# A change to a kernel

A Trainium2 kernel in raw Bass. Each change is traced through the code before it is run; then its result is given, and at the end why.

## The inputs

From the reference program:

~~~python
kernel_name = 'mk_adaln_ffn_d1_seqx_r2_eb3615'
_drawn_inputs = setup_inputs
def setup_inputs(seed: int=0):
    np.random.seed(seed)
    _w = jnp.asarray
    def _rec_inputs():
        import jax
        import jax.numpy as jnp
        _rk = jax.random.key(seed)
        x = -0.0003929 + 0.9999 * jax.random.normal(jax.random.fold_in(_rk, 1), (4, 1024, 512), jnp.float32)
        _lenS = 1024 - jax.random.randint(jax.random.fold_in(_rk, 7), (4,), 0, max(1, 1024 // 4) + 1, jnp.int32)
        _lenS2 = 1024 - jax.random.randint(jax.random.fold_in(_rk, 8), (4,), 0, max(1, 1024 // 4) + 1, jnp.int32)
        itok_B_0_63 = jax.random.randint(jax.random.fold_in(_rk, 11), (4,), 0, 64, jnp.int32)
        return (x, itok_B_0_63)
    x, itok_B_0_63 = _rec_inputs()
    def _L0_cond_setup():
        import jax, jax.numpy as jnp
        import numpy as np
        NUM_CATEGORIES = 64
        INPUT_DIM = 512
        HIDDEN_DIM = 512
        B = 128
        S = 64
        key = jax.random.key(seed)
        kx, kc, kw = jax.random.split(key, 3)
        x = jax.random.normal(kx, (B, S, INPUT_DIM), dtype=jnp.float32)
        cat_ids = jax.random.randint(kc, (B,), 0, NUM_CATEGORIES, dtype=jnp.int32)
        W = 0.02 * jax.random.normal(kw, (NUM_CATEGORIES, INPUT_DIM, HIDDEN_DIM), dtype=jnp.float32)
        b = jnp.zeros((NUM_CATEGORIES, HIDDEN_DIM), dtype=jnp.float32)
        return {'x': x, 'cat_ids': cat_ids, 'W': W, 'b': b}
    _L0_cond_all = _L0_cond_setup()
    _L0_cond_in = {k: v for k, v in _L0_cond_all.items() if k in ('W', 'b')}
    del _L0_cond_all
    def _L0_ffn_setup():
        import math
        import jax, jax.numpy as jnp
        import numpy as np
        B, S, D, F, E = (8, 1024, 512, 2048, 8)
        CAPACITY_FACTOR = 1.0
        key = jax.random.key(seed)
        k1, k2, k3, k4 = jax.random.split(key, 4)
        x = jax.random.normal(k1, (B, S, D), dtype=jnp.float32)
        Wr = jax.random.normal(k2, (D, E), dtype=jnp.float32) * (1.0 / math.sqrt(D))
        W1 = jax.random.normal(k3, (E, D, F), dtype=jnp.float32) * (1.0 / math.sqrt(D))
        W2 = jax.random.normal(k4, (E, F, D), dtype=jnp.float32) * (1.0 / math.sqrt(F))
        return {'x': x, 'Wr': Wr, 'W1': W1, 'W2': W2}
    _L0_ffn_all = _L0_ffn_setup()
    _L0_ffn_in = {k: v for k, v in _L0_ffn_all.items() if k in ('Wr', 'W1', 'W2')}
    del _L0_ffn_all
    return {'x': x, 'itok_B_0_63': itok_B_0_63, 'L0_cond_W': _L0_cond_in['W'], 'L0_cond_b': _L0_cond_in['b'], 'L0_ffn_Wr': _L0_ffn_in['Wr'], 'L0_ffn_W1': _L0_ffn_in['W1'], 'L0_ffn_W2': _L0_ffn_in['W2']}
def setup_inputs(seed=0):
    import zlib
    import numpy as np
    out = dict(_drawn_inputs(seed))
    spreads = {'L0_cond_b': (0.0, 0.1)}
    factors = {}
    for name, (base, spread) in spreads.items():
        noise = np.random.default_rng([zlib.crc32(name.encode()), seed]).standard_normal(out[name].shape)
        drawn = base * np.exp(spread * noise) if base else spread * noise
        out[name] = jnp.asarray(drawn.astype(out[name].dtype))
    for name, factor in factors.items():
        out[name] = (out[name] * factor).astype(out[name].dtype)
    return out
~~~

## The kernel

This version passes the check below. Parts that the changes do not touch are left out, as marked.

~~~python
import concourse.bass as bass
from concourse import mybir
from contextlib import ExitStack
def moe_kernel(nc, x, x_t, cat, cond_w, cond_wt, cond_b, w_r, w_1, w_2, out, h_rows):
    f32, f32r = mybir.dt.float32, mybir.dt.float32r
    bf16, f16, u32 = mybir.dt.bfloat16, mybir.dt.float16, mybir.dt.uint32
    ALU = mybir.AluOpType
    ACTF = mybir.ActivationFunctionType
    AX = mybir.AxisListType
    P = 128
    TOKENS, D = x.shape
    E = w_r.shape[1]
    F = w_1.shape[2]
    CATS = cond_w.shape[0]
    BATCH = cat.shape[1]
    CAP = TOKENS // E
    DK = D // P
    CH = 512
    TPC = CH // P
    NCH = TOKENS // CH
    NT = TOKENS // P
    CPB = NCH // BATCH
    SB = CAP // P
    FT = F // P
# ... lines 25 to 37 stand in the diff
    Q = 6
    SKIP = 2 * TOKENS
    ctx = ExitStack()
    with ctx:
        def sb(name, shape, dt):
            return ctx.enter_context(nc.sbuf_tensor(name, shape, dt))
        def sem(name):
            return ctx.enter_context(nc.semaphore(name))
        stage = sb("stage", [P, 4, DK, CH], f32)
        w1s = sb("w1_split", [P, 2, 2, DK, CH], f32r)
        w2s = sb("w2_split", [P, 2, 2, DK, CH], f32r)
        xts = sb("xt_split", [P, 4, 2, DK, CH], f32r)
# ... lines 50 to 84 stand in the diff
        tok_all = sb("tok_all", [P, E, SB], u32)
        put_all = sb("put_all", [P, E, SB], u32)
        p_low = sb("p_low", [P, E, SB], f32)
        p_all = sb("p_all", [P, E, SB], f32)
        p_cur = sb("p_cur", [P, SB], f32)
        y_ps = ctx.enter_context(nc.psum_tensor("y_ps", [P, SB, D], f32))
        acc_ps = ctx.enter_context(nc.psum_tensor("acc_ps", [P, 2, CH], f32))
# ... lines 92 to 101 stand in the diff
        s_brow = [sem(f"bias_rows{b}_loaded") for b in range(BATCH)]
        s_x0 = [sem(f"first_xt_block{k}") for k in range(DK)]
# ... lines 104 to 111 stand in the diff
        s_wlo = sem("cond_lo_done")
        s_lt = sem("logits_t_done")
        s_ltc = sem("logits_t_copied")
        s_lg = sem("logits_done")
        s_diff = sem("diff_done")
        s_exp = sem("exp_done")
        s_oh = sem("onehot_done")
        s_rank = sem("rank_done")
        s_sel = sem("select_done")
        s_tab = sem("table_step_done")
# ... lines 122 to 139 left out
        s_hg = [sem(f"h_gathered{n}") for n in range(SB)]
# ... lines 141 to 150 left out
        def _(sp):
            def load_w1(e, q, slot):
                sp.dma_start(stage[:, slot, :, :],
                             w1_v[:, bass.ds(e, 1), :, q * CH:(q + 1) * CH].rearrange("p o k f -> p (o k) f")
                             ).then_inc(s_stage[slot], 16)
            def load_w2(n, slot):
                sp.dma_start(stage[:, 2 + slot, :, :],
                             w2_v[:, bass.ds(n, 1), :, :].rearrange("p o k d -> p (o k) d")
                             ).then_inc(s_stage[2 + slot], 16)
            sp.dma_start(cat_sb[0:1, :], cat).then_inc(s_cat, 16)
            sp.wait_ge(s_cat, 16)
            cats = [sp.value_load(cat_sb[0:1, b:b + 1], min_val=0, max_val=CATS - 1) for b in range(BATCH)]
            def cond_view(b):
                return cond_w[bass.ds(cats[b], 1), :, :].rearrange("o (k p) h -> p (o k) h", p=P)
            for k in range(DK):
                sp.dma_start(stage[:, 1, k, :], cond_view(0)[:, k, :]).then_inc(s_w0[k], 16)
            def load_cond_wt(b):
                sp.dma_start(stage[:, 0, :, :], cond_wt[bass.ds(cats[b], 1), :, :].rearrange(
                    "o (p k) d -> p (o k) d", p=P)).then_inc(s_stage[0], 16)
            def load_xt(c):
                sp.dma_start(stage[:, 2 + c % 2, :, :], xt_v[:, :, c * CH:(c + 1) * CH]
                             ).then_inc(s_stage[2 + c % 2], 16)
            def copy_x(b):
                n = TOKENS // BATCH
                sp.dma_start(out[b * n:(b + 1) * n, :], x[b * n:(b + 1) * n, :]).then_inc(s_keep, 16)
            load_xt(1)
            def load_bias_rows(b):
                sp.dma_start(b_rows[:, b, :], cond_b[bass.ds(cats[b], 1), :].to_broadcast([P, D])
                             ).then_inc(s_brow[b], 16)
# ... lines 180 to 207 stand in the diff
                sp.wait_ge(s_accf, TPC * (NCH - 1) + t + 1)
                sp.dma_start(h_v[:, NCH - 1, t, :], rows[:, (NCH - 1) % 2, t, :]).then_inc(s_hlast, 16)
            def load_later(e, q):
                later = q + 2
                sp.wait_ge(s_w1lo, e * (2 * QN) + 2 * (q + 1))
                load_w1(e + later // QN, later % QN, q % 2)
                sp.wait_ge(s_w2lo, e * (2 * QN) + 2 * (q + 1))
                load_w2(e * QN + later, q % 2)
            for s in range(SB):
                sp.wait_ge(s_hg[s], 16)
            with sp.Fori(0, E - 1) as e:
                for q in range(QN):
                    load_later(e, q)
            for q in range(QN - 2):
                load_later(E - 1, q)
            sp.wait_ge(s_w1lo, 2 * (E * QN - 1))
            sp.sem_inc(s_stage[0], 16)
            sp.wait_ge(s_w2lo, 2 * (E * QN - 1))
            sp.sem_inc(s_stage[2], 16)
        @block.gpsimd
# ... lines 228 to 234 stand in the diff
            nc.gpsimd.memset(count[:, 0, :], 0.0).then_inc(s_mask, 1)
            pool.wait_ge(s_mask, 6)
            nc.gpsimd.affine_select(out=ident[:, :], in_=ident[:, :], compare_op=ALU.not_equal, fill=1.0,
                                    base=0, pattern=[[-1, P]], channel_multiplier=1).then_inc(s_mask, 1)
            nc.gpsimd.affine_select(out=before[:, :], in_=before[:, :], compare_op=ALU.is_gt, fill=0.0,
# ... lines 240 to 246 stand in the diff
            nc.gpsimd.iota(payload[:, :, 1], pattern=[[0, NT]], base=0, channel_multiplier=1,
                           allow_small_or_imprecise_dtypes=True).then_inc(s_mask, 1)
            for c in range(NCH - 1):
                pool.wait_ge(s_accf, TPC * (c + 1))
                pool.dma_start(h_v[:, c, :, :], rows[:, c % 2, :, :]).then_inc(s_hst[c % 2], 16)
            def gather(which, source, e, done):
                for s in range(SB):
# ... lines 254 to 258 left out
            pool.wait_ge(s_hst[0], 16 * (NCH // 2))
            pool.wait_ge(s_hst[1], 16 * (NCH // 2 - 1))
            pool.wait_ge(s_hlast, 16 * TPC)
            gather(0, h_rows, 0, s_hg)
            gather(1, x, 0, [s_xg] * SB)
            pool.wait_ge(s_tp, DK)
            gather(0, h_rows, 1, s_hg)
            pool.wait_ge(s_keep, 16 * BATCH)
            for e in range(E):
                for s in range(SB):
# ... lines 269 to 273 left out
                for s in range(SB):
                    pool.wait_ge(s_y, SB * e + s + 2)
                    pool.indirect_dma_start(
                        out=out, out_offset=bass.IndirectOffsetOnAxis(ap=put_all[:, e, s:s + 1], axis=0),
                        in_=rows[:, 1, s, :], in_offset=None,
                        bounds_check=TOKENS - 1, oob_is_err=False).then_inc(s_put, 16)
                pool.wait_ge(s_put, 16 * SB * (e + 1))
                if e + 1 < E:
# ... lines 282 to 297 stand in the diff
                else:
                    act.wait_ge(s_stage[1], 16 * b)
                if b >= 2:
# ... lines 301 to 316 stand in the diff
                nc.scalar.activation(w1s[:, slot, HI, ks, :], stage[:, slot, ks, :], ACTF.Copy
                                     ).then_inc(s_w1hi, 1)
            def split_w2(half, stage_count, slot):
                act.wait_ge(s_stage[2 + slot], stage_count)
                ks = slice(2 * half, 2 * half + 2)
                nc.scalar.activation(w2s[:, slot, HI, ks, :], stage[:, 2 + slot, ks, :], ACTF.Copy
                                     ).then_inc(s_w2hi, 1)
# ... lines 324 to 341 stand in the diff
                    exps(CHOOSE.index(n))
                if n in SPLIT_W1:
                    split_w1(SPLIT_W1.index(n), 16 * (A_LOADS[0] + 1), 0)
                if n in SPLIT_W2:
                    split_w2(SPLIT_W2.index(n), 16 * (A_LOADS[2] + 1), 0)
            def split_xe(n, par, k, bank):
                act.wait_ge(s_tp, n + 1)
                nc.scalar.activation(xts[:, par, HI, k, :], bank, ACTF.Copy).then_inc(s_xehi, 1)
            for k in range(DK):
                split_xe(k, 0, k, y_ps[:, k, :])
            with act.Fori(0, E // 2) as pair:
                for par in range(2):
                    for j in range(FT):
                        q, m = j // QF, j % QF
                        tile = pair * (2 * FT) + par * FT + j
                        act.wait_ge(s_acc, NT + 1 + tile)
                        nc.scalar.activation(hts[:, j % 2, HI, :], acc_ps[:, j % 2, :], ACTF.Relu
                                             ).then_inc(s_hhi, 1)
                        slot = (q + 1) % 2
                        full = pair * (16 * QN) + 16 * ((par * QN + q + 1) // 2 + 1)
                        if m < 2:
                            split_w1(m, full + 16 * A_LOADS[slot], slot)
                        else:
                            split_w2(m - 2, full + 16 * A_LOADS[2 + slot], slot)
                        if FT // 2 - 2 <= j < FT // 2 - 2 + DK:
                            k = j - (FT // 2 - 2)
                            split_xe(pair * (2 * DK) + (par + 1) * DK + k, 1 - par, k, tp_ps[:, k % 2, :])
        @block.vector
        def _(dve):
            chained = [0]
            def then(ins):
# ... lines 373 to 394 stand in the diff
                    dve.wait_ge(s_hst[c % 2], 16 * (c // 2))
                dve.wait_ge(s_acc, n + 1)
                if n % (TPC * CPB) == 0:
                    dve.wait_ge(s_brow[c // CPB], 16)
# ... lines 399 to 448 stand in the diff
                dve.wait_ge(s_w1hi, count)
                ks = slice(2 * half, 2 * half + 2)
                nc.vector.tensor_tensor(w1s[:, slot, LO, ks, :], stage[:, slot, ks, :],
                                        w1s[:, slot, HI, ks, :].bitcast(f32), ALU.subtract).then_inc(s_w1lo, 1)
            def split_w2(half, count, slot):
                dve.wait_ge(s_w2hi, count)
                ks = slice(2 * half, 2 * half + 2)
                nc.vector.tensor_tensor(w2s[:, slot, LO, ks, :], stage[:, 2 + slot, ks, :],
# ... lines 457 to 463 stand in the diff
                                                    table[:, :, :, 1].rearrange(by_e), ALU.mult, ALU.add))
                then(nc.vector.tensor_copy(tok_all[:, :, :], tok_f[:, :, :]))
                then(nc.vector.tensor_scalar(hole[:, :, :], table[:, :, :, 2].rearrange(by_e), -float(SKIP),
                                             float(SKIP), ALU.mult, ALU.add))
                then(nc.vector.tensor_tensor(put_all[:, :, :], tok_f[:, :, :], hole[:, :, :], ALU.add))
                then(nc.vector.tensor_tensor(p_low[:, :, :], table[:, :, :, 4].rearrange(by_e),
# ... lines 470 to 487 stand in the diff
                            split_cond(b, k)
                if n in CHOOSE:
# ... lines 490 to 497 stand in the diff
                    split_w2(SPLIT_W2.index(n), SPLIT_W2.index(n) + 1, 0)
                if n == FILL[-1] + 1:
                    make_tables()
            def split_xe(n, par, k, bank):
                dve.wait_ge(s_xehi, n + 1)
                nc.vector.tensor_tensor(xts[:, par, LO, k, :], bank,
                                        xts[:, par, HI, k, :].bitcast(f32), ALU.subtract).then_inc(s_xelo, 1)
            for k in range(DK):
                split_xe(k, 0, k, y_ps[:, k, :])
            dve.wait_ge(s_idx, 1)
            dve.sem_inc(s_y, 1)
            with dve.Fori(0, E // 2) as pair:
                for par in range(2):
                    e = pair * 2 + par
                    for j in range(FT):
                        q, m = j // QF, j % QF
                        tile = pair * (2 * FT) + par * FT + j
                        dve.wait_ge(s_hhi, tile + 1)
                        nc.vector.scalar_tensor_tensor(hts[:, j % 2, LO, :], acc_ps[:, j % 2, :], 0.0,
                                                       hts[:, j % 2, HI, :].bitcast(f32), ALU.max, ALU.subtract
                                                       ).then_inc(s_accf, 1)
                        slot = (q + 1) % 2
                        halves = pair * (4 * QN) + 2 * (par * QN + q + 1)
                        if m < 2:
                            split_w1(m, halves + m + 1, slot)
                        else:
                            split_w2(m - 2, halves + m - 1, slot)
                        if FT // 2 - 2 <= j < FT // 2 - 2 + DK:
                            k = j - (FT // 2 - 2)
                            split_xe(pair * (2 * DK) + (par + 1) * DK + k, 1 - par, k, tp_ps[:, k % 2, :])
                    dve.wait_ge(s_y, e * SB + 1)
                    nc.vector.tensor_copy(p_cur[:, :], p_all[:, bass.ds(e, 1), :].rearrange("p o s -> p (o s)")
                                          ).then_inc(s_pcur, 1)
                    dve.wait_ge(s_pcur, e + 1)
                    dve.wait_ge(s_xg, e * 64 + 64)
                    for s in range(SB):
                        dve.wait_ge(s_f2, e * SB + s + 1)
                        nc.vector.scalar_tensor_tensor(rows[:, 1, s, :], y_ps[:, s, :], p_cur[:, s:s + 1],
                                                       rows[:, 1, s, :], ALU.mult, ALU.add).then_inc(s_y, 1)
# ... lines 537 to 603 stand in the diff
                for k in range(DK):
                    if n == 0:
                        pe.wait_ge(s_wlo, k + 1)
                    for a, w in PARTS:
                        last = nc.tensor.matmul(cond_ps[n % 3], xts[:, c % 4, a, k, t * P:(t + 1) * P],
                                                w2s[:, (c // CPB) % 2, w, k, :],
                                                start=(k == 0 and (a, w) == (HI, HI)),
                                                stop=(k == DK - 1 and (a, w) == (LO, HI)))
                last.then_inc(s_acc, 1)
            def keep_warm(times):
                for _ in range(times):
                    nc.tensor.matmul(acc_ps[:, 1, :], ones[:, :], zeros[:, :], start=True, stop=True)
            pe.wait_ge(s_mask, 2)
            keep_warm(KEEP_FIRST)
            for n in range(NT):
                cond_tile(n // TPC, n % TPC)
                if n == 0:
                    pe.wait_ge(s_mask, 12)
# ... lines 622 to 629 stand in the diff
                    by_token(CHOOSE.index(n))
                if n in PLACE:
                    rank_of(PLACE.index(n))
            def transpose_block(bank, s, k):
                return nc.tensor.transpose(bank[:, s * P:(s + 1) * P], rows[:, 0, s, k * P:(k + 1) * P], ident[:, :])
            pe.wait_ge(s_accf, NT)
            keep_warm(KEEP_GATHER)
            for s in range(SB):
                pe.wait_ge(s_hg[s], 16)
                for k in range(DK):
                    last = transpose_block(y_ps[:, k, :], s, k)
                    if s == SB - 1:
                        last.then_inc(s_tp, 1)
                if s < SB - 1:
                    keep_warm(KEEP_BLOCK)
            with pe.Fori(0, E // 2) as pair:
                for par in range(2):
                    def second(j):
                        slot, kk = (j // QF) % 2, j % QF
                        tile = pair * (2 * FT) + par * FT + j
                        if kk == 0:
                            pe.wait_ge(s_w2lo, pair * (4 * QN) + 2 * (par * QN + j // QF + 1))
                        if j == 0:
                            pe.wait_ge(s_y, pair * (2 * SB) + par * SB + 1)
                        pe.wait_ge(s_accf, NT + 1 + tile)
                        for s in range(SB):
                            for a, w in PARTS:
                                last = nc.tensor.matmul(y_ps[:, s, :], hts[:, j % 2, a, s * P:(s + 1) * P],
                                                        w2s[:, slot, w, kk, :],
                                                        start=(j == 0 and (a, w) == (HI, HI)),
                                                        stop=(j == FT - 1 and (a, w) == (LO, HI)))
                            if j == FT - 1:
                                last.then_inc(s_f2, 1)
                    for j in range(FT):
                        slot, jj = (j // QF) % 2, j % QF
                        tile = pair * (2 * FT) + par * FT + j
                        if jj == 0:
                            pe.wait_ge(s_w1lo, pair * (4 * QN) + 2 * (par * QN + j // QF + 1))
                        pe.wait_ge(s_accf, NT - 1 + tile)
                        for k in range(DK):
                            if j == 0:
                                pe.wait_ge(s_xelo, pair * (2 * DK) + par * DK + k + 1)
                            for w, a in PARTS:
                                last = nc.tensor.matmul(acc_ps[:, j % 2, :], w1s[:, slot, w, k, jj * P:(jj + 1) * P],
# ... lines 674 to 676 left out
                        last.then_inc(s_acc, 1)
                        if FT // 2 - 2 <= j < FT // 2 - 2 + DK:
                            k = j - (FT // 2 - 2)
                            if k == 0:
                                pe.wait_ge(s_rows, pair * 2 + par + 1)
                            pe.wait_ge(s_xelo, pair * (2 * DK) + (par + 1) * DK + k - 1)
                            for s in range(SB):
                                last = transpose_block(tp_ps[:, k % 2, :], s, k)
                            last.then_inc(s_tp, 1)
# ... lines 686 to 714 left out
~~~

## The check

Each version is built for the chip and then run in the instruction-level simulator with its race detector on. The run must end, and the outputs must be finite and agree with the reference within bounds. A version can fail by a data race, a semaphore race, a deadlock, NaN or inf, wrong values, a read of memory that it has not written, or a refusal by the build. The simulator fills memory that was never written with NaN and refuses most reads of bytes that still belong to an earlier tile.

## Change 1, to the kernel above

~~~diff
--- before.py
+++ after.py
@@ -25,13 +25,16 @@
     QF = CH // P
     QN = F // CH
     HI, LO = 0, 1
-    ROUTE = [3, 5, 7, 9] + [TPC * (c - 1) for c in range(4, NCH)]
-    CHOOSE = [n + 1 for n in ROUTE]
-    PLACE = [n + 2 for n in ROUTE]
-    FILL = [n + 4 for n in ROUTE]
-    PRODUCT = [ROUTE[CPB * b] - (2 if b > 1 else 1) for b in range(BATCH)]
-    SPLIT_X = [None, (1, 1, 2, 2), (4, 4, 5, 5), (6, 6, 7, 7)] + [range(TPC * (c - 2), TPC * (c - 1)) for c in range(4, NCH)]
-    SPLIT_W = [None, (4, 5, 6, 6)] + [tuple(2 * TPC * (b - 1) + n for n in (1, 3, 3, 4)) for b in range(2, BATCH)]
+    TPB = TPC * CPB
+    G = 32
+    M_TURN = [1, 7, 13, 19]
+    M_SUM = [2, 8, 14, 20]
+    ROUTE = [3, 4, 9, 10, 15, 17, 22, 24]
+    CHOOSE = [5, 11, 18, 25]
+    PLACE = [6, 13, 20, 27]
+    FILL = [8, 15, 22, 29]
+    SPLIT_X = [None, (1, 2), (4, 5), (6, 7)] + [(TPC * (c - 2), TPC * (c - 2) + 2) for c in range(4, NCH)]
+    SPLIT_W = [None, (4, 5, 6, 6)] + [tuple(2 * TPC * (b - 1) + n for n in (1, 3, 3, 5)) for b in range(2, BATCH)]
     KEEP_FIRST, KEEP_GATHER, KEEP_BLOCK = 22, 20, 2
     SPLIT_W1 = [NT - 8, NT - 5]
     SPLIT_W2 = [NT - 4, NT - 2]
@@ -50,35 +53,35 @@
         hts = xts[:, 2, 0, :, :].rearrange("p (r s) c -> p r s c", r=2)
         rows = sb("rows", [P, 2, TPC, D], f32)
         b_rows = sb("b_rows", [P, BATCH, D], f32)
-        select = sb("select", [P, 2, TPC, CAP], bf16)
-        logits_t = sb("logits_t", [16, 2, CH], f32)
+        select = sb("select", [P, TPB, CAP], bf16)
+        logits_t = sb("logits_t", [P, 2, CH], f32)
         ident = sb("ident", [P, P], f32)
         iota_c = sb("iota_c", [P, CAP], f16)
         before = sb("before", [P, P], bf16)
         ones = sb("ones", [P, P], bf16)
-        wr16 = sb("wr16", [P, DK, 16], f32)
+        wr32 = sb("wr32", [P, DK, G], f32)
+        fold = sb("fold", [P, E], f32)
+        m32 = sb("m32", [P, 2, DK, G], f32)
         b_col = sb("b_col", [P, BATCH, DK], f32)
         cat_sb = sb("cat_sb", [1, BATCH], mybir.dt.int32)
-        m_split = sb("m_split", [P, DK, 16], f32r)
-        bias16 = sb("bias16", [16, 2], f32)
+        bias_g = sb("bias_g", [P, 2], f32)
         zeros = sb("zeros", [P, CH], bf16)
-        first_e = sb("first_e", [P, TPC, E], f32)
-        lg = sb("lg", [P, TPC, E], f32)
-        top = sb("top", [P, TPC], f32)
-        diff = sb("diff", [P, 2, TPC, E], f32)
-        score = sb("score", [P, TPC, E], f32)
-        best = sb("best", [P, TPC], f32)
-        onehot = sb("onehot", [P, 2, TPC, E], bf16)
+        first_e = sb("first_e", [P, TPB, E], f32)
+        top = sb("top", [P, TPB], f32)
+        diff = sb("diff", [P, TPB, E], f32)
+        score = sb("score", [P, TPB, E], f32)
+        best = sb("best", [P, TPB], f32)
+        onehot = sb("onehot", [P, TPB, E], bf16)
         count = sb("count", [P, 2, E], bf16)
         added = sb("added", [P, E], f32)
-        expo = sb("expo", [P, 2, TPC, E], f32)
-        total = sb("total", [P, TPC], f32)
-        prob = sb("prob", [P, TPC], f32)
-        rest = sb("rest", [P, TPC], f32)
+        expo = sb("expo", [P, TPB, E], f32)
+        total = sb("total", [P, TPB], f32)
+        prob = sb("prob", [P, TPB], f32)
+        rest = sb("rest", [P, TPB], f32)
         payload = sb("payload", [P, NT, Q], bf16)
-        packed = sb("packed", [P, 2, TPC, E, Q], bf16)
-        ranks = sb("ranks", [P, TPC, E], f32)
-        rank = sb("rank", [P, TPC], f32)
+        packed = sb("packed", [P, TPB, E, Q], bf16)
+        ranks = sb("ranks", [P, TPB, E], f32)
+        rank = sb("rank", [P, TPB], f32)
         table = sb("table", [P, SB, E, Q], f32)
         tok_f = sb("tok_f", [P, E, SB], f32)
         hole = sb("hole", [P, E, SB], f32)
@@ -92,10 +95,11 @@
         tp_ps = ctx.enter_context(nc.psum_tensor("tp_ps", [P, 2, CH], f32))
         cond_ps = [acc_ps[:, 0, :], acc_ps[:, 1, :], tp_ps[:, 1, :]]
         table_ps = y_ps[:, 0, 0:SB * E * Q].rearrange("p (s n) -> p s n", s=SB)
-        tok_ps = y_ps[:, 1, 0:TPC * 16].rearrange("p (t s) -> p t s", t=TPC)
-        rank_ps = y_ps[:, 2, 0:TPC * E]
+        tok_ps = y_ps[:, 1, 0:TPB * E].rearrange("p (t e) -> p t e", t=TPB)
+        rank_ps = y_ps[:, 2, 0:TPB * E]
         m_ps = y_ps[:, 3, 0:DK * E].rearrange("p (m e) -> p m e", m=DK)
-        bias_ps = y_ps[0:16, 3, DK * E:DK * E + 1]
+        bias_ps = y_ps[:, 3, DK * E:DK * E + 1]
+        turn_ps = tp_ps[:, 0, :]
         s_cat = sem("cat_loaded")
         s_const = sem("small_loaded")
         s_wr0 = sem("wr_zeroed")
@@ -104,8 +108,11 @@
         s_w0 = [sem(f"first_cond_block{k}") for k in range(DK)]
         s_stage = [sem(f"stage{n}_full") for n in range(4)]
         s_mask = sem("masks_made")
+        s_turn = sem("m_turned")
+        s_turnc = sem("m_turned_copied")
         s_m = sem("m_product_done")
-        s_msplit = sem("m_split_done")
+        s_mcopy = sem("m_copied")
+        s_fold = sem("fold_made")
         s_xhi = sem("xt_hi_done")
         s_xlo = sem("xt_lo_done")
         s_whi = sem("cond_hi_done")
@@ -180,28 +187,32 @@
             load_bias_rows(0)
             load_cond_wt(0)
             sp.wait_ge(s_wr0, 1)
-            sp.dma_start(wr16[:, :, 0:E], w_r.rearrange("(p k) e -> p k e", p=P)).then_inc(s_const, 16)
+            sp.dma_start(wr32[:, :, 0:E], w_r.rearrange("(p k) e -> p k e", p=P)).then_inc(s_const, 16)
             for b in range(BATCH):
                 sp.dma_start(b_col[:, b, :], cond_b[bass.ds(cats[b], 1), :].rearrange("o (p k) -> p (o k)", p=P)
                              ).then_inc(s_const, 16)
             for b in range(1, BATCH):
-                sp.wait_ge(s_xlo, DK * (CPB * b - 1))
+                sp.wait_ge(s_xlo, 2 * (CPB * b - 1) + DK - 2)
+                sp.wait_ge(s_lt, CPB * b - 1)
                 load_xt(CPB * b)
                 sp.wait_ge(s_wlo, DK * b)
                 sp.dma_start(stage[:, 1, :, :], cond_view(b)).then_inc(s_stage[1], 16)
-                sp.wait_ge(s_m, b)
+                sp.wait_ge(s_turn, b)
                 load_cond_wt(b)
-                sp.wait_ge(s_xlo, DK * CPB * b)
+                sp.wait_ge(s_xlo, 2 * CPB * b + DK - 2)
+                sp.wait_ge(s_lt, CPB * b)
                 load_xt(CPB * b + 1)
                 load_bias_rows(b)
                 copy_x(b)
-            sp.wait_ge(s_m, BATCH)
+            sp.wait_ge(s_turn, BATCH)
             load_w1(0, 0, 0)
-            sp.wait_ge(s_xlo, DK * (NCH - 1))
+            sp.wait_ge(s_xlo, 2 * (NCH - 1) + DK - 2)
+            sp.wait_ge(s_lt, NCH - 1)
             load_w2(0, 0)
             sp.wait_ge(s_wlo, DK * BATCH)
             load_w1(0, 1, 1)
-            sp.wait_ge(s_xlo, DK * NCH)
+            sp.wait_ge(s_xlo, 2 * NCH + DK - 2)
+            sp.wait_ge(s_lt, NCH)
             load_w2(1, 1)
             copy_x(0)
             for t in range(TPC):
@@ -228,7 +239,8 @@
         def _(pool):
             nc.gpsimd.memset(ones[:, :], 1.0).then_inc(s_mask, 1)
             nc.gpsimd.memset(zeros[:, :], 0.0).then_inc(s_mask, 1)
-            nc.gpsimd.memset(wr16[:, :, :], 0.0).then_inc(s_wr0, 1)
+            nc.gpsimd.memset(wr32[:, :, :], 0.0).then_inc(s_wr0, 1)
+            nc.gpsimd.memset(m32[:, :, :, :], 0.0).then_inc(s_wr0, 1)
             nc.gpsimd.memset(ident[:, :], 0.0).then_inc(s_mask, 1)
             nc.gpsimd.memset(before[:, :], 1.0).then_inc(s_mask, 1)
             nc.gpsimd.memset(payload[:, :, :], 1.0).then_inc(s_mask, 1)
@@ -240,7 +252,7 @@
                                     base=0, pattern=[[1, P]], channel_multiplier=-1).then_inc(s_mask, 1)
             nc.gpsimd.iota(iota_c[:, :], pattern=[[1, CAP]], base=0, channel_multiplier=0,
                            allow_small_or_imprecise_dtypes=True).then_inc(s_mask, 1)
-            nc.gpsimd.iota(first_e[:, :, :], pattern=[[0, TPC], [-1, E]], base=E, channel_multiplier=0,
+            nc.gpsimd.iota(first_e[:, :, :], pattern=[[0, TPB], [-1, E]], base=E, channel_multiplier=0,
                            allow_small_or_imprecise_dtypes=True).then_inc(s_mask, 1)
             nc.gpsimd.iota(payload[:, :, 0], pattern=[[1, NT]], base=0, channel_multiplier=0,
                            allow_small_or_imprecise_dtypes=True).then_inc(s_mask, 1)
@@ -282,16 +294,17 @@
                     gather(1, x, e + 1, [s_xg] * SB)
         @block.scalar
         def _(act):
-            def split_xt(c, k):
-                if c == 0:
-                    act.wait_ge(s_x0[k], 16)
-                else:
-                    slot = 2 + c % 2
-                    act.wait_ge(s_stage[slot], 16 * ((c + 1) // 2))
+            def split_xt(c, h):
+                slot = 2 + c % 2
+                act.wait_ge(s_stage[slot], 16 * ((c + 1) // 2))
                 if c >= 4:
                     act.wait_ge(s_acc, TPC * (c - 3))
-                nc.scalar.activation(xts[:, c % 4, HI, k, :], stage[:, 2 + c % 2, k, :], ACTF.Copy
+                ks = slice(2 * h, 2 * h + 2)
+                nc.scalar.activation(xts[:, c % 4, HI, ks, :], stage[:, slot, ks, :], ACTF.Copy
                                      ).then_inc(s_xhi, 1)
+            def split_first(k):
+                act.wait_ge(s_x0[k], 16)
+                nc.scalar.activation(xts[:, 0, HI, k, :], stage[:, 2, k, :], ACTF.Copy).then_inc(s_xhi, 1)
             def split_cond(b, k):
                 if b == 0:
                     act.wait_ge(s_w0[k], 16)
@@ -301,16 +314,19 @@
                     act.wait_ge(s_acc, TPC * CPB * (b - 1))
                 nc.scalar.activation(w2s[:, b % 2, HI, k, :], stage[:, 1, k, :], ACTF.Copy
                                      ).then_inc(s_whi, 1)
+            def copy_turned(b):
+                act.wait_ge(s_turn, b + 1)
+                if b >= 1:
+                    act.wait_ge(s_lg, b)
+                nc.scalar.activation(logits_t[:, 1, :], turn_ps, ACTF.Copy).then_inc(s_turnc, 1)
             def copy_logits(c):
-                act.wait_ge(s_msplit, c // CPB + 1)
+                act.wait_ge(s_mcopy, c // CPB + 1)
                 act.wait_ge(s_lt, c + 1)
-                if c >= 2:
-                    act.wait_ge(s_lg, c - 1)
-                nc.scalar.activation(logits_t[:, c % 2, :], tp_ps[0:16, 0, :], ACTF.Identity,
-                                     bias=bias16[:, (c // CPB) % 2:(c // CPB) % 2 + 1]).then_inc(s_ltc, 1)
-            def exps(c):
-                act.wait_ge(s_diff, c + 1)
-                nc.scalar.activation(expo[:, c % 2, :, :], diff[:, c % 2, :, :], ACTF.Exp).then_inc(s_exp, 1)
+                nc.scalar.activation(logits_t[:, c % 2, :], turn_ps, ACTF.Identity,
+                                     bias=bias_g[:, (c // CPB) % 2:(c // CPB) % 2 + 1]).then_inc(s_ltc, 1)
+            def exps(b):
+                act.wait_ge(s_diff, b + 1)
+                nc.scalar.activation(expo[:, :, :], diff[:, :, :], ACTF.Exp).then_inc(s_exp, 1)
             def split_w1(half, stage_count, slot):
                 act.wait_ge(s_stage[slot], stage_count)
                 ks = slice(2 * half, 2 * half + 2)
@@ -324,18 +340,20 @@
             for k in range(DK):
                 act.dma_start(stage[:, 2, k, :], xt_v[:, k, 0:CH]).then_inc(s_x0[k], 16)
             for k in range(DK):
-                split_xt(0, k)
+                split_first(k)
             for k in range(DK):
                 split_cond(0, k)
             for n in range(NT):
                 for c in range(1, NCH):
-                    for k in range(DK):
-                        if SPLIT_X[c][k] == n:
-                            split_xt(c, k)
+                    for h in range(2):
+                        if SPLIT_X[c][h] == n:
+                            split_xt(c, h)
                 for b in range(1, BATCH):
                     for k in range(DK):
                         if SPLIT_W[b][k] == n:
                             split_cond(b, k)
+                if n in M_TURN:
+                    copy_turned(M_TURN.index(n))
                 if n in ROUTE:
                     copy_logits(ROUTE.index(n))
                 if n in CHOOSE:
@@ -373,22 +391,25 @@
                 chained[0] += 1
                 ins.then_inc(s_dve, 1)
                 dve.wait_ge(s_dve, chained[0])
-            def split_xt(c, k):
-                dve.wait_ge(s_xhi, DK * c + k + 1)
-                nc.vector.tensor_tensor(xts[:, c % 4, LO, k, :], stage[:, 2 + c % 2, k, :],
-                                        xts[:, c % 4, HI, k, :].bitcast(f32), ALU.subtract).then_inc(s_xlo, 1)
+            def split_xt(c, h):
+                dve.wait_ge(s_xhi, DK + 2 * (c - 1) + h + 1)
+                ks = slice(2 * h, 2 * h + 2)
+                nc.vector.tensor_tensor(xts[:, c % 4, LO, ks, :], stage[:, 2 + c % 2, ks, :],
+                                        xts[:, c % 4, HI, ks, :].bitcast(f32), ALU.subtract).then_inc(s_xlo, 1)
+            def split_first(k):
+                dve.wait_ge(s_xhi, k + 1)
+                nc.vector.tensor_tensor(xts[:, 0, LO, k, :], stage[:, 2, k, :],
+                                        xts[:, 0, HI, k, :].bitcast(f32), ALU.subtract).then_inc(s_xlo, 1)
             def split_cond(b, k):
                 dve.wait_ge(s_whi, DK * b + k + 1)
                 nc.vector.tensor_tensor(w2s[:, b % 2, LO, k, :], stage[:, 1, k, :],
                                         w2s[:, b % 2, HI, k, :].bitcast(f32), ALU.subtract).then_inc(s_wlo, 1)
-            def split_m(b):
+            def copy_m(b):
                 dve.wait_ge(s_m, b + 1)
-                then(nc.vector.tensor_copy(m_split[:, :, 0:E], m_ps))
-                nc.vector.tensor_tensor(m_split[:, :, E:2 * E], m_ps, m_split[:, :, 0:E].bitcast(f32),
-                                        ALU.subtract)
                 if b >= 2:
                     dve.wait_ge(s_ltc, CPB * (b - 1))
-                nc.vector.tensor_copy(bias16[:, b % 2:b % 2 + 1], bias_ps).then_inc(s_msplit, 1)
+                nc.vector.tensor_copy(m32[:, b % 2, :, 0:E], m_ps)
+                nc.vector.tensor_copy(bias_g[:, b % 2:b % 2 + 1], bias_ps).then_inc(s_mcopy, 1)
             def store_h(c, t):
                 n = TPC * c + t
                 if t == 0 and c >= 2:
@@ -399,50 +420,48 @@
                 nc.vector.tensor_tensor(rows[:, c % 2, t, :], cond_ps[n % 3], b_rows[:, c // CPB, :],
                                         ALU.add).then_inc(s_accf, 1)
             def wide(v):
-                return v.unsqueeze(2).to_broadcast([P, TPC, E])
-            def choose(c):
-                par = c % 2
-                dve.wait_ge(s_lg, c + 1)
-                then(nc.vector.tensor_reduce(lg[:, :, :], tok_ps.rearrange("p t (s e) -> p t e s", s=2),
-                                             AX.X, ALU.add))
-                then(nc.vector.tensor_reduce(top[:, :], lg[:, :, :], AX.X, ALU.max))
-                if c >= 2:
-                    dve.wait_ge(s_exp, c - 1)
+                return v.unsqueeze(2).to_broadcast([P, TPB, E])
+            def choose(b):
+                dve.wait_ge(s_lg, b + 1)
+                then(nc.vector.tensor_reduce(top[:, :], tok_ps, AX.X, ALU.max))
+                if b >= 1:
+                    dve.wait_ge(s_exp, b)
                 chained[0] += 1
-                nc.vector.tensor_tensor(diff[:, par, :, :], lg[:, :, :], wide(top[:, :]), ALU.subtract
+                nc.vector.tensor_tensor(diff[:, :, :], tok_ps, wide(top[:, :]), ALU.subtract
                                         ).then_inc(s_diff, 1)
                 chained[0] -= 1
-                dve.wait_ge(s_diff, c + 1)
-                then(nc.vector.scalar_tensor_tensor(score[:, :, :], diff[:, par, :, :], 0.0, first_e[:, :, :],
+                dve.wait_ge(s_diff, b + 1)
+                then(nc.vector.scalar_tensor_tensor(score[:, :, :], diff[:, :, :], 0.0, first_e[:, :, :],
                                                     ALU.is_equal, ALU.mult))
                 then(nc.vector.tensor_reduce(best[:, :], score[:, :, :], AX.X, ALU.max))
-                then(nc.vector.tensor_tensor(onehot[:, par, :, :], score[:, :, :], wide(best[:, :]), ALU.is_equal))
-                then(nc.vector.tensor_reduce(added[:, :], onehot[:, par, :, :].rearrange("p t e -> p e t"),
+                if b >= 1:
+                    dve.wait_ge(s_rank, b)
+                then(nc.vector.tensor_tensor(onehot[:, :, :], score[:, :, :], wide(best[:, :]), ALU.is_equal))
+                then(nc.vector.tensor_reduce(added[:, :], onehot[:, :, :].rearrange("p t e -> p e t"),
                                              AX.X, ALU.add))
-                nc.vector.tensor_tensor(count[:, 1 - par, :], count[:, par, :], added[:, :], ALU.add
+                nc.vector.tensor_tensor(count[:, 1 - b % 2, :], count[:, b % 2, :], added[:, :], ALU.add
                                         ).then_inc(s_oh, 1)
-            def place(c):
-                par = c % 2
-                tiles = slice(TPC * c, TPC * (c + 1))
-                dve.wait_ge(s_exp, c + 1)
-                then(nc.vector.tensor_reduce(total[:, :], expo[:, par, :, :], AX.X, ALU.add))
+            def place(b):
+                tiles = slice(TPB * b, TPB * (b + 1))
+                dve.wait_ge(s_exp, b + 1)
+                then(nc.vector.tensor_reduce(total[:, :], expo[:, :, :], AX.X, ALU.add))
                 then(nc.vector.reciprocal(prob[:, :], total[:, :]))
                 then(nc.vector.tensor_copy(payload[:, tiles, 3], prob[:, :]))
                 then(nc.vector.tensor_tensor(rest[:, :], prob[:, :], payload[:, tiles, 3], ALU.subtract))
                 then(nc.vector.tensor_copy(payload[:, tiles, 4], rest[:, :]))
                 then(nc.vector.tensor_tensor(payload[:, tiles, 5], rest[:, :], payload[:, tiles, 4], ALU.subtract))
-                if c >= 2:
-                    dve.wait_ge(s_tab, c - 1)
-                nc.vector.tensor_tensor(packed[:, par, :, :, :],
-                                        onehot[:, par, :, :].unsqueeze(3).to_broadcast([P, TPC, E, Q]),
-                                        payload[:, tiles, :].unsqueeze(2).to_broadcast([P, TPC, E, Q]),
+                if b >= 1:
+                    dve.wait_ge(s_tab, b)
+                nc.vector.tensor_tensor(packed[:, :, :, :],
+                                        onehot[:, :, :].unsqueeze(3).to_broadcast([P, TPB, E, Q]),
+                                        payload[:, tiles, :].unsqueeze(2).to_broadcast([P, TPB, E, Q]),
                                         ALU.mult)
-                dve.wait_ge(s_rank, c + 1)
-                then(nc.vector.tensor_tensor(ranks[:, :, :], rank_ps.rearrange("p (t e) -> p t e", t=TPC),
-                                             onehot[:, par, :, :], ALU.mult))
+                dve.wait_ge(s_rank, b + 1)
+                then(nc.vector.tensor_tensor(ranks[:, :, :], rank_ps.rearrange("p (t e) -> p t e", t=TPB),
+                                             onehot[:, :, :], ALU.mult))
                 then(nc.vector.tensor_reduce(rank[:, :], ranks[:, :, :], AX.X, ALU.add))
-                for t in range(TPC):
-                    last = nc.vector.tensor_scalar(select[:, par, t, :], iota_c[:, :], rank[:, t:t + 1], None,
+                for t in range(TPB):
+                    last = nc.vector.tensor_scalar(select[:, t, :], iota_c[:, :], rank[:, t:t + 1], None,
                                                    ALU.is_equal)
                 last.then_inc(s_sel, 1)
             def split_w1(half, count, slot):
@@ -457,7 +476,7 @@
                                         w2s[:, slot, HI, ks, :].bitcast(f32), ALU.subtract).then_inc(s_w2lo, 1)
             def make_tables():
                 by_e = "p s e -> p e s"
-                dve.wait_ge(s_tab, NCH)
+                dve.wait_ge(s_tab, BATCH)
                 then(nc.vector.tensor_copy(table[:, :, :, :].rearrange("p s e q -> p s (e q)"),
                                            table_ps))
                 then(nc.vector.scalar_tensor_tensor(tok_f[:, :, :], table[:, :, :, 0].rearrange(by_e), float(P),
@@ -470,18 +489,21 @@
                                              table[:, :, :, 5].rearrange(by_e), ALU.add))
                 nc.vector.tensor_tensor(p_all[:, :, :], table[:, :, :, 3].rearrange(by_e), p_low[:, :, :],
                                         ALU.add).then_inc(s_idx, 1)
+            then(nc.vector.memset(fold[:, :], 0.0))
+            dve.wait_ge(s_mask, 12)
+            for g in range(DK):
+                last = nc.vector.tensor_copy(fold[g * G:g * G + E, :], ident[g * G:g * G + E, g * G:g * G + E])
+            last.then_inc(s_fold, 1)
             for k in range(DK):
-                split_xt(0, k)
+                split_first(k)
             for k in range(DK):
                 split_cond(0, k)
             for n in range(NT):
                 store_h(n // TPC, n % TPC)
-                if n == 0:
-                    dve.wait_ge(s_mask, 12)
                 for c in range(1, NCH):
-                    for k in range(DK):
-                        if SPLIT_X[c][k] == n:
-                            split_xt(c, k)
+                    for h in range(2):
+                        if SPLIT_X[c][h] == n:
+                            split_xt(c, h)
                 for b in range(1, BATCH):
                     for k in range(DK):
                         if SPLIT_W[b][k] == n:
@@ -490,8 +512,8 @@
                     choose(CHOOSE.index(n))
                 if n in PLACE:
                     place(PLACE.index(n))
-                if n in PRODUCT:
-                    split_m(PRODUCT.index(n))
+                if n in M_SUM:
+                    copy_m(M_SUM.index(n))
                 if n in SPLIT_W1:
                     split_w1(SPLIT_W1.index(n), SPLIT_W1.index(n) + 1, 0)
                 if n in SPLIT_W2:
@@ -537,67 +559,78 @@
         @block.tensor
         def _(pe):
             PARTS = ((HI, HI), (HI, LO), (LO, HI))
-            def m_product(b):
+            def m_turn(b):
                 pe.wait_ge(s_stage[0], 16 * (b + 1))
                 if b == 0:
                     pe.wait_ge(s_const, 16 * (BATCH + 1))
+                    pe.wait_ge(s_wr0, 2)
                 else:
-                    pe.wait_ge(s_msplit, b)
+                    pe.wait_ge(s_ltc, CPB * b)
+                    pe.wait_ge(s_mcopy, b)
+                for k in range(DK):
+                    nc.tensor.matmul(turn_ps[k * G:(k + 1) * G, :], wr32[:, k, :], stage[:, 0, k, :],
+                                     start=True, stop=True)
+                for k in range(DK):
+                    last = nc.tensor.matmul(bias_ps[k * G:(k + 1) * G, :], wr32[:, k, :], b_col[:, b, k:k + 1],
+                                            start=True, stop=True)
+                last.then_inc(s_turn, 1)
+            def m_sum(b):
+                pe.wait_ge(s_turnc, b + 1)
+                if b == 0:
+                    pe.wait_ge(s_fold, 1)
                 for m in range(DK):
-                    for k in range(DK):
-                        nc.tensor.matmul(m_ps[:, m, :], stage[:, 0, k, m * P:(m + 1) * P], wr16[:, k, 0:E],
-                                         start=(k == 0), stop=(k == DK - 1))
-                for k in range(DK):
-                    last = nc.tensor.matmul(bias_ps, wr16[:, k, :], b_col[:, b, k:k + 1],
-                                            start=(k == 0), stop=(k == DK - 1))
+                    last = nc.tensor.matmul(m_ps[:, m, :], logits_t[:, 1, m * P:(m + 1) * P], fold[:, :],
+                                            start=True, stop=True)
                 last.then_inc(s_m, 1)
             def route(c):
-                pe.wait_ge(s_msplit, c // CPB + 1)
-                pe.wait_ge(s_xlo, DK * (c + 1))
+                pe.wait_ge(s_mcopy, c // CPB + 1)
                 if c >= 1:
+                    pe.wait_ge(s_stage[2 + c % 2], 16 * ((c + 1) // 2))
+                if c % CPB:
                     pe.wait_ge(s_ltc, c)
                 for k in range(DK):
-                    for part in (HI, LO):
-                        last = nc.tensor.matmul(tp_ps[0:16, 0, :], m_split[:, k, :], xts[:, c % 4, part, k, :],
-                                                start=(k == 0 and part == HI), stop=(k == DK - 1 and part == LO))
+                    last = nc.tensor.matmul(turn_ps[k * G:(k + 1) * G, :], m32[:, (c // CPB) % 2, k, :],
+                                            stage[:, 2 + c % 2, k, :], start=True, stop=True)
                 last.then_inc(s_lt, 1)
-            def by_token(c):
-                pe.wait_ge(s_ltc, c + 1)
-                if c >= 1:
-                    pe.wait_ge(s_oh, c)
-                for t in range(TPC):
-                    last = nc.tensor.transpose(tok_ps[:, t, :], logits_t[:, c % 2, t * P:(t + 1) * P],
-                                               ident[0:16, 0:16])
+            def by_token(b):
+                pe.wait_ge(s_ltc, CPB * (b + 1))
+                if b >= 1:
+                    pe.wait_ge(s_oh, b)
+                for t in range(TPB):
+                    last = nc.tensor.matmul(tok_ps[:, t, :], logits_t[:, t // TPC, (t % TPC) * P:(t % TPC + 1) * P],
+                                            fold[:, :], start=True, stop=True)
                 last.then_inc(s_lg, 1)
-            def rank_of(c):
-                pe.wait_ge(s_oh, c + 1)
-                if c >= 1:
-                    pe.wait_ge(s_sel, c)
-                nc.tensor.matmul(rank_ps, before[:, :], onehot[:, c % 2, :, :].rearrange("p t e -> p (t e)"),
+            def rank_of(b):
+                pe.wait_ge(s_oh, b + 1)
+                if b >= 1:
+                    pe.wait_ge(s_sel, b)
+                nc.tensor.matmul(rank_ps, before[:, :], onehot[:, :, :].rearrange("p t e -> p (t e)"),
                                  start=True, stop=False)
-                for t in range(TPC - 1):
-                    later = TPC - 1 - t
+                for t in range(TPB - 1):
+                    later = TPB - 1 - t
                     nc.tensor.matmul(rank_ps[:, (t + 1) * E:], ones[:, :],
-                                     onehot[:, c % 2, t:t + 1, :].to_broadcast([P, later, E]),
+                                     onehot[:, t:t + 1, :].to_broadcast([P, later, E]),
                                      start=False, stop=False)
                 nc.tensor.matmul(rank_ps, ones[:, :],
-                                 count[:, c % 2, :].unsqueeze(1).to_broadcast([P, TPC, E]),
+                                 count[:, b % 2, :].unsqueeze(1).to_broadcast([P, TPB, E]),
                                  start=False, stop=True).then_inc(s_rank, 1)
-            def fill_table(c):
-                pe.wait_ge(s_sel, c + 1)
-                for t in range(TPC):
+            def fill_table(b):
+                pe.wait_ge(s_sel, b + 1)
+                for t in range(TPB):
                     for s in range(SB):
-                        last = nc.tensor.matmul(table_ps[:, s, :], select[:, c % 2, t, s * P:(s + 1) * P],
-                                                packed[:, c % 2, t, :, :].rearrange("p e q -> p (e q)"),
-                                                start=False, stop=(c, t, s) == (NCH - 1, TPC - 1, SB - 1))
+                        last = nc.tensor.matmul(table_ps[:, s, :], select[:, t, s * P:(s + 1) * P],
+                                                packed[:, t, :, :].rearrange("p e q -> p (e q)"),
+                                                start=False, stop=(b, t, s) == (BATCH - 1, TPB - 1, SB - 1))
                 last.then_inc(s_tab, 1)
             def open_table():
                 nc.tensor.matmul(table_ps.rearrange("p s n -> p (s n)"), ones[:, :], zeros[:, 0:SB * E * Q],
                                  start=True, stop=False)
             def cond_tile(c, t):
                 n = TPC * c + t
-                if t == 0 and n > 0:
-                    pe.wait_ge(s_xlo, DK * (c + 1))
+                if n == 0:
+                    pe.wait_ge(s_xlo, DK)
+                elif t == 0:
+                    pe.wait_ge(s_xlo, DK + 2 * c)
                     pe.wait_ge(s_wlo, DK * (c // CPB + 1))
                 if n >= 3:
                     pe.wait_ge(s_accf, n - 2)
@@ -622,8 +655,10 @@
                     open_table()
                 if n in FILL:
                     fill_table(FILL.index(n))
-                if n in PRODUCT:
-                    m_product(PRODUCT.index(n))
+                if n in M_TURN:
+                    m_turn(M_TURN.index(n))
+                if n in M_SUM:
+                    m_sum(M_SUM.index(n))
                 if n in ROUTE:
                     route(ROUTE.index(n))
                 if n in CHOOSE:
~~~

### Trace

1. The diff, in order.
 - Constants: TPB and G are new. M_TURN and M_SUM replace PRODUCT. ROUTE, CHOOSE, PLACE, FILL, SPLIT_X and SPLIT_W are redrawn; CHOOSE, PLACE and FILL now go per batch.
 - SBUF: wr32, fold, m32 and bias_g are new; `select`, `onehot` and `packed` lose their two-slot parity; `logits_t` has 128 partitions.
 - PSUM: tok_ps (y_ps bank 1), rank_ps (bank 2), bias_ps (bank 3, all partitions), turn_ps (tp_ps bank 0).
 - Semaphores: s_turn, s_turnc, s_mcopy and s_fold are new.
 - SP: stage refills now wait on half-chunk counts of s_xlo, and on s_turn and s_lt.
 - Pool: two memsets increment s_wr0; first_e is wider.
 - ACT: half-chunk splits, copy_turned, new copy_logits and exps.
 - DVE: half-chunk splits, copy_m, per-batch choose and place, fold.
 - PE: m_turn, m_sum, route reading `stage`, by_token through fold, per-batch rank and table, new cond_tile counts.

2. Sizes that follow from the shapes: TOKENS=4096, D=512, E=8, BATCH=4, DK=4, TPC=4, NCH=8, CPB=2, NT=32, TPB=8, SB=4. `select` is 8·512·2 = 8 KiB per partition, before 2·4·512·2, the same. `logits_t` is 4 KiB per partition either way. m32 adds 2·4·32·4 = 1 KiB, and the rest is small, so space raises no doubt.

3. Is the new product the same matrix? m_turn writes `turn_ps[k * G:(k + 1) * G, :]`, rows 32k..32k+31, from `wr32[:, k, :]` and `stage[:, 0, k, :]`; both put hidden index p·4+k on partition p. fold has a one at (32g+e, e), so m_sum adds the four partials to give M[128m+p, e]. The bias is likewise a partial per group, added by Identity and summed by fold in by_token. Every row of wr32 and m32 is memset first; `pe.wait_ge(s_wr0, 2)` covers both. The values are right. The column positions 0/32/64/96 match the Trainium skill's TensorE page, which takes the column tile from the output's start partition.

4. Is a PSUM bank shared unsafely? turn_ps: m_turn waits `s_ltc, CPB * b`; an even chunk's route waits s_mcopy, behind s_m and s_turnc; an odd chunk's waits `s_ltc, c`. Bank 3: m_turn waits `s_mcopy, b` before rewriting the bias column. Each bias and M matmul is its own start/stop, so the bank-wide clearing of written-bits that the Trainium skill's PSUM page states breaks no sum. These close.

5. Is `logits_t[:, 1, :]` overwritten too early, as it serves both M and odd chunks? copy_turned(b) waits `s_lg, b`, so by_token(b-1) has read it. copy_logits waits `s_mcopy, c // CPB + 1`, which follows m_sum's read. Closed. `select`, `packed` and `onehot` are single now: place waits `s_tab, b`, choose waits `s_rank, b`, and place's own reads of onehot are covered by the `then` wait after the ranks multiply. Closed.

6. Are the s_xlo counts right? split_first gives 4, each later chunk 2, so chunk c ends at 4+2c. For b=1, `2 * (CPB * b - 1) + DK - 2` = 4, chunk 0; then 6, chunk 1. For b=2: 8 and 10. Last: 16 and 18. All name the chunk whose stage slot is refilled. The s_lt counts 1, 2, 3, 4, ..., 7, 8 likewise name the route that read the slot. The refill is data-safe; what remains is whether each route can run early enough for the split that needs the refill.

7. First batch by hand. PE n=1: m_turn(0). ACT n=1: split_xt(1,0), copy_turned(0). PE n=2: m_sum(0); DVE n=2: split_xt(1,1), then copy_m(0), s_mcopy=1. PE n=3: route(0), s_lt=1. SP then issues load_xt(2); ACT's split_xt(2,0) at n=4 waits `s_stage[2]` ≥ 16 and gets it. PE n=4: cond_tile(4) needs s_xlo 6, made at DVE n=1 and 2; route(1), s_lt=2, releasing load_xt(3), which is wanted at n=6. No cycle yet: copy_m(0) at n=2 stands ahead of the chunk 2 split at n=4.

8. Second batch. SPLIT_X[4] = (8, 10), so chunk 4's first half falls at n=8. M_SUM[1] = 8, ROUTE[2] = 9. Question: what does chunk 4's load need? It goes to stage slot 2. SP for b=2 waits `sp.wait_ge(s_lt, CPB * b - 1)`, that is 3, before load_xt(4). s_lt reaches 3 only when route(2) completes, which PE issues at n=9.

9. What does route(2) need? `pe.wait_ge(s_mcopy, c // CPB + 1)` with c=2 is s_mcopy ≥ 2, and copy_m(1) alone makes the second increment. DVE issues copy_m(1) at n=8, at `if n in M_SUM:`, which stands in the loop body after `split_xt(c, h)`.

10. So at n=8 DVE first runs split_xt(4,0): `dve.wait_ge(s_xhi, DK + 2 * (c - 1) + h + 1)` = 4+6+0+1 = 11. s_xhi has 4 from split_first and 6 from chunks 1 to 3, so 10. The eleventh increment is ACT's split_xt(4,0), which first does `act.wait_ge(s_stage[slot], 16 * ((c + 1) // 2))`, s_stage[2] ≥ 32. Only load_xt(2) has incremented it by then: 16. The second 16 is load_xt(4).

11. The ring: DVE split_xt(4,0) waits for ACT split_xt(4,0), which waits for load_xt(4), which waits for s_lt=3, which waits for PE route(2), which waits for s_mcopy=2, which stands behind DVE split_xt(4,0). Can some other increment break it? s_stage[2]'s other increments are load_w2 and the late `sp.sem_inc(s_stage[2], 16)`, both after load_xt(4) in SP's program. s_lt is incremented only in route, s_mcopy only in copy_m. None can. Every wait precedes its instruction in program order, so timing does not matter.

12. Does anything fail before? PE reaches n=8: fill_table(0) has s_sel 1 from place(0) at n=6, and m_sum(1) has s_turnc 2 from ACT n=7, whose `s_lg, 1` comes from by_token(0) at n=5. PE goes on to n=9, where cond_tile(9) needs s_accf 7, already made, and stops in route(2). place(0) at DVE n=6 gets s_rank 1 from PE n=6, and exps(0) at ACT n=5 gets s_diff 1. No race or unwritten read shows up to there; fold is complete behind `s_fold`.

13. Forecast: the arithmetic, banks and reuse waits close, but the new s_lt wait on the refill of stage slot 2, with chunk 4's first split at n=8 ahead of copy_m(1) on DVE, makes a closed ring of waits on every schedule. The kernel should hang at tile 8 or 9.

Verdict before the run: it deadlocks (chance of passing: 3 in 100).

### Result

The version deadlocked.

~~~text
DeadlockException: Deadlock detected!
simulate(): machine quiescent with 16 timeline(s) still parked — deadlock:
  core 0 I-1219: parked on SemWait { wait: SyncWait { sync_type: semaphore, id: 125, ant_name: Some("xt_hi_done"), wait_mode: sem_ge_imm, wait_value: Some(11), wait_reg: None }, receive_overhead_ns: 7 }
  core 0 I-153: parked on SemWait { wait: SyncWait { sync_type: semaphore, id: 129, ant_name: Some("logits_t_done"), wait_mode: sem_ge_imm, wait_value: Some(3), wait_reg: None }, receive_overhead_ns: 0 }
  core 0 I-2074: parked on SemWait { wait: SyncWait { sync_type: semaphore, id: 123, ant_name: Some("m_copied"), wait_mode: sem_ge_imm, wait_value: Some(2), wait_reg: None }, receive_overhead_ns: 12 }
  core 0 I-321: parked on SemWait { wait: SyncWait { sync_type: semaphore, id: 140, ant_name: Some("acc_free"), wait_mode: sem_ge_imm, wait_value: Some(12), wait_reg: None }, receive_overhead_ns: 8 }
[cut]
~~~

## Trying a fix

Steps 8 to 11 found this. `xt_hi_done` 11 is DVE in split_xt(4,0), `logits_t_done` 3 SP before load_xt(4), `m_copied` 2 PE in route(2); the rest is cut. `SPLIT_X[4][0]` of 8 must fall after copy_m(1), so tile 9.

~~~diff
--- before.py
+++ after.py
@@ -34,5 +34,5 @@
     PLACE = [6, 13, 20, 27]
     FILL = [8, 15, 22, 29]
-    SPLIT_X = [None, (1, 2), (4, 5), (6, 7)] + [(TPC * (c - 2), TPC * (c - 2) + 2) for c in range(4, NCH)]
+    SPLIT_X = [None, (1, 2), (4, 5), (6, 7), (9, 10)] + [(TPC * (c - 2), TPC * (c - 2) + 2) for c in range(5, NCH)]
     SPLIT_W = [None, (4, 5, 6, 6)] + [tuple(2 * TPC * (b - 1) + n for n in (1, 3, 3, 5)) for b in range(2, BATCH)]
     KEEP_FIRST, KEEP_GATHER, KEEP_BLOCK = 22, 20, 2
~~~

DVE now issues copy_m(1) at tile 8, so route(2) raises s_lt to 3 and load_xt(4) goes out without waiting for either split. Chunk 4 still ends at s_xlo 12 before tile 16. Chunks 5, 6 and 7 split from 12, 16 and 20, after routes at 10, 15 and 17, so their refills close no ring. No count or space changes. What remains is a race or wrong value past tile 9, which the hang hid. Chance of passing: 88 in 100.

The patched version passed the check.

The run confirms that a later first split of chunk 4 lets all 32 tiles finish, with values in bounds; the patched version was not run on a chip. It cures the fault and moves the first half of chunk 4 by one tile. "the rest is cut" is false: the entry `acc_free` 12 is printed too. "must fall after copy_m(1), so tile 9" is too strong: tile 10 also lies after it and before tile 16.

## Why change 1 failed

The rule comes from the code: each engine runs its waits in program order, so a wait for a refill may not stand ahead of an instruction that the refill itself needs. Before the change, the wait directly ahead of each `load_xt` refill in the batch loop was on s_xlo, and route read `xts`, so SP had no wait on route's s_lt. A chip would hang too; the Trainium skill's page on debugging hangs lists unsatisfiable semaphore waits as a cause.

The trace in hindsight. The forecast was right, and by the real cause; steps 8 to 11 decided it. Step 11 is false in one detail: "s_stage[2]'s other increments are load_w2 and the late" sem_inc. `load_xt(6)` increments it as well; it too stands after `load_xt(4)` in SP's program, so the ring holds. The result bears out step 12 that nothing failed earlier, and the patched version's pass shows no fault in the arithmetic, banks and reuse of steps 3 to 6.

To carry over. When a refill starts to wait for a new consumer of its staging slot, check by program order that no engine's wait for that refill stands ahead of an instruction which the consumer needs, at every tile of a hand-written schedule.
